# A change to a kernel

A Trainium2 kernel in raw Bass. Each change is traced through the code before it is run; then its result is given, and at the end why.

## The inputs

From the reference program:

~~~python
kernel_name = 'mk_gnn_preln_d2_gnn_r8_2e2e8d'
~~~

The reference program's inputs, by name, type and shape:

~~~text
x: float32 [6250, 160]
src: int32 [200000]
dst: int32 [200000]
edge_attr_3: float32 [200000, 3]
edge_attr_4: float32 [200000, 4]
edge_attr_64: float32 [200000, 64]
node_vec1: float32 [6250, 1]
L0_gnn_W_skip0: float32 [64, 96]
L0_gnn_W_skip1: float32 [32, 32]
L0_gnn_W_nl0: float32 [64, 64]
L0_gnn_W_nl1: float32 [32, 32]
L0_gnn_W_fc1: float32 [64, 64]
L0_gnn_W_fc2: float32 [64, 224]
L0_gnn_W_out_s: float32 [96, 96]
L0_gnn_W_out_v: float32 [128, 32]
L1_gnn_lin1_ws: float32 [64, 64]
L1_gnn_lin1_wv: float32 [32, 32]
L1_gnn_fc_w1: float32 [64, 64]
L1_gnn_fc_w2: float32 [64, 224]
L1_gnn_sc_ws: float32 [64, 96]
L1_gnn_sc_wv: float32 [32, 32]
L1_gnn_lin2_ws: float32 [96, 96]
L1_gnn_lin2_wv: float32 [128, 32]
~~~

## The kernel

This version passes the check below. Parts that the changes do not touch are left out, as marked.

~~~python
import numpy as np
import concourse.bass as bass
from concourse import mybir
from contextlib import ExitStack
FP32 = mybir.dt.float32
INT32 = mybir.dt.int32
ALU = mybir.AluOpType
ACT = mybir.ActivationFunctionType
AX = mybir.AxisListType
P = 125
NODES = 6250
EDGES = 200000
S_CH, V_CH = 64, 32
CH = S_CH + 3 * V_CH
# ... lines 15 to 17 left out
G = 8
GROUPS = EDGES // (P * G)
HID = 64
WCOLS = 224
MSG = 96 + 3 * 128
# ... lines 23 to 28 stand in the diff
ACC_ROWS = NODES + 2 * P
LANES = 128
WINDOW = 128
ZERO_PARTS = 6
ZERO_COLS = ACC_ROWS // P * OUT // ZERO_PARTS
MAPS = CH + OUT
# ... lines 35 to 37 left out
def bc(ap, axis, n):
    ap = ap.unsqueeze(axis)
    shape = list(ap.shape)
    shape[axis] = n
    return ap.to_broadcast(shape)
def due(n, least=1):
    return not isinstance(n, int) or n >= least
def loop(engine, first, end, body, peel=1):
    for i in range(first, first + peel):
        body(i)
    with engine.Fori(first + peel, end) as i:
        body(i)
def exists(i):
    return not isinstance(i, int) or i >= 0
class Phase:
    pass
def allocate(nc, ctx):
    k = Phase()
    def sb(name, shape, dt=FP32):
        return ctx.enter_context(nc.sbuf_tensor(name, shape, dt))
# ... lines 58 to 64 stand in the diff
    k.iota_row = sb("iota_row", [128, WINDOW])
    k.base = sb("base", [128, GROUPS])
    k.base_i = sb("base_i", [128, GROUPS], INT32)
    k.near_i = sb("near_i", [128, GROUPS, 2], INT32)
    k.near_rows = sb("near_rows", [128, GROUPS])
    k.moved = sb("moved", [128, GROUPS])
    k.narrow = sb("narrow", [128, 1], INT32)
# ... lines 72 to 79 left out
    k.banks = [ctx.enter_context(nc.psum_tensor(f"bank{n}", [128, BANK], FP32)) for n in range(8)]
    k.table = [nc.dram_tensor(f"table{l}", [NODES, CH], FP32).ap() for l in (0, 1)]
    k.x1 = nc.dram_tensor("x1", [P, NT * CH], FP32).ap()
    k.spans = nc.dram_tensor("spans", [GROUPS // 2, 8], FP32).ap()
    k.rhat = nc.dram_tensor("rhat", [P, GROUPS * G * 3], FP32).ap()
    k.acc = [[nc.dram_tensor(f"acc{l}_{n}", [ACC_ROWS, OUT], FP32).ap() for n in range(ACCS)]
# ... lines 86 to 90 left out
def zero_past_nodes(engine, k, layer):
    rows = k.acc[layer][0][NODES:ACC_ROWS, :].rearrange("(p t) c -> p (t c)", p=P)
    engine.dma_start(rows, k.zero[:, 0:2 * OUT]).then_inc(k.zeroed[layer], 16)
ZEROINGS = (ACCS - 1) * ZERO_PARTS + 1
def setup_phase(nc, k, w, ea3, attr, dst_col):
    ctx = ExitStack()
    with ctx:
        def sb(name, shape, dt=FP32):
            return ctx.enter_context(nc.sbuf_tensor(name, shape, dt))
        def sem(name):
            return ctx.enter_context(nc.semaphore(name))
# ... lines 102 to 108 left out
        PART = GROUPS // 2
        dst = sb("dst", [P, GROUPS, G], INT32)
        ends_p = sb("ends_p", [P, 8, PART])
        ends = sb("ends", [PART, 8])
        ends_row = sb("ends_row", [128, PART, 8])
# ... lines 114 to 119 left out
        iota_m = sb("iota_m", [128, 1])
        step = sb("step", [128, GROUPS])
        least_step = sb("least_step", [128, 1])
        fits = sb("fits", [128, 1])
        iota_ri = sb("iota_ri", [128, WINDOW], INT32)
        iota_pi = sb("iota_pi", [128, 1], INT32)
        iota_p = sb("iota_p", [128, 1])
        s_cleared, s_weights, s_attr = sem("cleared"), sem("weights"), sem("attr")
        s_ea = [sem(f"ea_in{c}") for c in range(CHUNKS)]
        s_sum, s_norm, s_step, s_unit, s_stored = (
            sem("sum_sq"), sem("norm"), sem("dve_step"), sem("unit"), sem("rhat_stored"))
        s_filled, s_mask = sem("filled"), sem("masks")
        s_dst, s_ends_p, s_ends_ps, s_ends, s_spans, s_row, s_last = (
            sem("dst_in"), sem("ends_p"), sem("ends_psum"), sem("ends"), sem("spans_out"), sem("ends_row"),
            sem("last"))
        block = ctx.enter_context(nc.Block())
        @block.sync
        def _(sp):
            sp.dma_start(dst[:, :, :].rearrange("p g j -> p (g j)"), dst_col).then_inc(s_dst, 16)
            for c in range(CHUNKS):
                sp.dma_start(ea[:, c, :], ea3[:, c * EC * 3:(c + 1) * EC * 3]).then_inc(s_ea[c], 16)
            sp.dma_start(k.attr_c[:, :], attr).then_inc(s_attr, 16)
            sp.wait_ge(s_cleared, 1)
            n = 0
            for l in (0, 1):
                a, b, fc1, fc2 = k.maps_a[l], k.maps_b[l], k.fc1[l], k.fc2[l]
                t0 = 128 + 96
                for to, of in (
                    (a[0:64, 0:64], w[l]["lin_s"]), (a[0:64, 128:224], w[l]["skip_s"]),
                    (a[64:96, 64:96], w[l]["lin_v"]), (a[96:128, 96:128], w[l]["lin_v"]),
# ... lines 150 to 159 left out
                ):
                    sp.dma_start(to, of).then_inc(s_weights, 16)
                    n += 1
                for half in (0, 64):
                    for to, of, size in ((W_SS, 0, 64), (W_SV, 64, 64), (W_VV, 128, 32),
                                         (W_DOT, 160, 32), (W_CROSS, 192, 32)):
                        sp.dma_start(fc2[half:half + 64, to:to + size],
                                     w[l]["fc2"][:, of:of + size]).then_inc(s_weights, 16)
                        n += 1
            sp.wait_ge(s_ends, 8)
            sp.dma_start(k.spans, ends[:, :]).then_inc(s_spans, 16)
            sp.wait_ge(s_spans, 16)
            sp.dma_start(ends_row[:, :, :].rearrange("p g e -> p (g e)"),
                         k.spans.rearrange("(o g) e -> o (g e)", o=1).to_broadcast([128, 4 * GROUPS])
                         ).then_inc(s_row, 16)
            for c in range(CHUNKS):
                sp.wait_ge(s_unit, c + 1)
                sp.dma_start(k.rhat[:, c * EC * 3:(c + 1) * EC * 3], ea[:, c, :]).then_inc(s_stored, 16)
            sp.wait_ge(s_stored, 16 * CHUNKS)
            sp.wait_ge(s_weights, 16 * n)
            sp.wait_ge(s_attr, 16)
        n_weights = 2 * (16 + 10)
        @block.gpsimd
        def _(pool):
            pool.iota(k.trash_i[:, :], pattern=[[0, 1]], base=NODES, channel_multiplier=1).then_inc(s_mask, 1)
# ... lines 185 to 196 stand in the diff
            for c in range(CHUNKS):
                act.wait_ge(s_sum, c + 1)
                if c:
# ... lines 200 to 202 left out
        def _(pe):
            pe.wait_ge(s_mask, 5)
            pe.wait_ge(s_ends_p, 8)
            for c in range(8):
                nc.tensor.transpose(k.banks[c][0:PART, 0:P], ends_p[:, c, :], k.ident[0:P, 0:P]).then_inc(s_ends_ps, 1)
        @block.vector
        def _(dve):
            nc.vector.memset(k.zero[:, :], 0.0)
            dve.wait_ge(s_dst, 16)
            halves_of = dst[:, :, :].rearrange("p g (h j) -> p (g h) j", h=2)
            for c in range(8):
                lo = PART * (c % 4)
                nc.vector.tensor_reduce(ends_p[:, c, :], halves_of[:, lo:lo + PART, :], AX.X,
                                        ALU.min if c < 4 else ALU.max).then_inc(s_ends_p, 1)
            for l in (0, 1):
                for weights in (k.maps_a[l], k.maps_b[l], k.fc1[l], k.map_q[l], k.map_yz[l]):
                    last = nc.vector.memset(weights[:, :], 0.0)
            last.then_inc(s_cleared, 1)
            steps = 0
            for c in range(CHUNKS):
                v = ea[:, c, :].rearrange("p (e i) -> p e i", i=3)
                dve.wait_ge(s_ea[c], 16)
                nc.vector.tensor_tensor(sq[:, :], ea[:, c, :], ea[:, c, :], ALU.mult).then_inc(s_step, 1)
                dve.wait_ge(s_step, 2 * c + 1)
                nc.vector.tensor_reduce(ss[:, :], sq[:, :].rearrange("p (e i) -> p e i", i=3), AX.X,
                                        ALU.add).then_inc(s_sum, 1)
                dve.wait_ge(s_norm, c + 1)
                nc.vector.reciprocal(inv[:, :], nrm[:, :]).then_inc(s_step, 1)
                dve.wait_ge(s_step, 2 * c + 2)
# ... lines 232 to 237 stand in the diff
                dve.wait_ge(s_ends_ps, c + 1)
                nc.vector.tensor_reduce(ends[:, c:c + 1], k.banks[c][0:PART, 0:P], AX.X,
                                        ALU.min if c < 4 else ALU.max).then_inc(s_ends, 1)
            dve.wait_ge(s_row, 16)
            dve.wait_ge(s_last, 1)
            by_half = ends_row[:, :, :].rearrange("p (g h) e -> p e g h", h=2)
            least, greatest = by_half[:, 0:4, :, :], by_half[:, 4:8, :, :]
            def parts(x):
                return x.rearrange("p (e g) -> p e g", e=4)
            def near_parts(x):
                return x.rearrange("p (e g h) -> p e g h", e=4, h=2)
            nc.vector.tensor_scalar(iota_m[0:NEAR, :], iota_p[0:NEAR, :], 0.0, None, ALU.add)
            nc.vector.tensor_scalar(iota_m[NEAR:128, :], iota_p[NEAR:128, :], -float(NEAR), None,
                                    ALU.add).then_inc(s_last, 1)
            nc.vector.tensor_tensor(parts(k.base[:, :]), least[:, :, :, 0], least[:, :, :, 1], ALU.min)
# ... lines 253 to 257 left out
            dve.wait_ge(s_last, 2)
            for h in (0, 1):
                rows = slice(NEAR * h, NEAR * (h + 1))
                last = nc.vector.tensor_scalar(parts(k.near_rows[rows, :]), least[rows, :, :, h],
                                               float(NODES - NEAR), iota_m[rows, 0:1], ALU.min, ALU.add)
            last.then_inc(s_last, 1)
            dve.wait_ge(s_last, 3)
            nc.vector.tensor_tensor(span[:, :], greatest_of[:, :], k.base[:, :], ALU.subtract)
            nc.vector.tensor_reduce(near_widest[:, :], near_span[:, :], AX.X, ALU.max).then_inc(s_last, 1)
            dve.wait_ge(s_last, 4)
# ... lines 268 to 271 left out
            nc.vector.tensor_reduce(widest[:, :], span[:, :], AX.X, ALU.max).then_inc(s_last, 1)
            dve.wait_ge(s_last, 5)
            nc.vector.tensor_scalar(k.moved[:, :], step[:, :], -1.0, iota_p[:, 0:1], ALU.mult, ALU.add)
            nc.vector.tensor_reduce(least_step[:, :], step[:, :], AX.X, ALU.min)
            nc.vector.scalar_tensor_tensor(fits[:, :], widest[:, :], float(WINDOW), near_fits[:, :], ALU.is_lt,
                                           ALU.mult).then_inc(s_last, 1)
            dve.wait_ge(s_last, 6)
            nc.vector.scalar_tensor_tensor(k.narrow[:, :], least_step[:, :], 0.0, fits[:, :], ALU.is_ge, ALU.mult)
            dve.wait_ge(s_weights, 16 * n_weights)
# ... lines 281 to 300 left out
def node_phase(nc, k, phase, x_in, x_out):
    combine, project = phase > 0, phase < 2
    ctx = ExitStack()
    with ctx:
        def sb(name, shape, dt=FP32):
            return ctx.enter_context(nc.sbuf_tensor(f"nodes{phase}_{name}", shape, dt))
        def sem(name):
            return ctx.enter_context(nc.semaphore(f"n{phase}_{name}"))
# ... lines 309 to 328 left out
        if project:
            std_ready, table_stored, skip_stored = sem("std_ready"), sem("table_stored"), sem("skip_stored")
            transposed, hT_ready, mapped, maps_ready = (
                sem("transposed"), sem("hT_ready"), sem("mapped"), sem("maps_ready"))
        last = phase - 1
# ... lines 334 to 352 left out
        def _(sp):
            def program(copies):
                def load(n, b):
                    sp.dma_start(x[b][:, :, :].rearrange("p t c -> p (t c)"),
                                 x_in[:, bass.ds(n * (NB * CH), NB * CH)]).then_inc(in_dma[b], 16)
                    for a in range(copies):
                        sums = k.acc[last][a][0:NODES, :].rearrange("(p t) c -> p (t c)", p=P)
# ... lines 360 to 375 left out
        def _(dve):
            def program(copies):
                def both(i):
                    for b in (0, 1):
# ... lines 380 to 382 left out
                        if combine:
# ... lines 384 to 400 left out
                            for c in range(3):
                                lo = S_CH + V_CH * c
                                ins = nc.vector.tensor_tensor(
# ... lines 404 to 438 left out
        def _(act):
# ... lines 440 to 448 left out
            def maps_out(n):
# ... lines 450 to 453 left out
                for t in range(NB):
# ... lines 455 to 458 left out
                    if phase == 1:
                        by_node = k.attr_c[:, bass.ds(n * NB + t, 1)]
                        nc.scalar.activation(maps[:, t, 0:128], bank[0:P, 0:128], ACT.Copy, scale=by_node)
                        nc.scalar.activation(maps[:, t, 128:CH], bank[0:P, MAPS_A:MAPS_A + V_CH], ACT.Copy,
                                             scale=by_node)
# ... lines 464 to 502 left out
        if project:
            @block.tensor
            def _(pe):
                def step(n):
# ... lines 507 to 509 left out
                    for t in range(NB):
# ... lines 511 to 513 left out
                        ins = nc.tensor.transpose(k.banks[bank][0:V_CH, col:col + P], h[:, t, 128:CH],
                                                  k.ident[0:P, 0:P])
                    ins.then_inc(transposed, 1)
# ... lines 517 to 519 left out
                    for t in range(NB):
                        bank = k.banks[3 + t]
                        nc.tensor.matmul(bank[0:P, 0:MAPS_A], hT_a[:, t, :], maps_a[:, :], start=True, stop=True)
                        nc.tensor.matmul(bank[0:P, MAPS_A:MAPS], hT_b[:, t, :], maps_b[:, :], start=True,
                                         stop=True).then_inc(mapped, 1)
                loop(pe, 0, STEPS, step)
def edge_phase(nc, k, layer, ef, idx, idx_rows, keycol, keys, vec, e0=None):
    ctx = ExitStack()
    with ctx:
        def sb(name, shape, dt=FP32):
            return ctx.enter_context(nc.sbuf_tensor(f"e{layer}_{name}", shape, dt))
        def two(name, shape, dt=FP32):
            return [sb(f"{name}{b}", shape, dt) for b in (0, 1)]
        def sem(name):
            return ctx.enter_context(nc.semaphore(f"e{layer}_{name}"))
        def sems(name, n=2):
            return [sem(f"{name}{m}") for m in range(n)]
        ef_in = two("ef", [128, 4 * P])
        idx_in = two("idx", [LANES, G], INT32)
        key_in = two("key", [P, G], INT32)
        keyrow = two("keyrow", [P, G, P], INT32)
        vec_in = two("vec", [P, G, 3])
        hid = two("hid", [128, 4 * P])
        wts = two("wts", [P, G, WCOLS])
        xg = two("xg", [LANES, G, CH])
        msg = two("msg", [P, G, MSG])
        same_in = two("same", [P, G, WINDOW])
        slot = two("slot", [LANES, G], INT32)
        outs = two("outs", [LANES, G, OUT])
        if layer == 1:
            e0_all = sb("e0_all", [P, GROUPS * G])
        qs = two("q", [P, G, S_CH])
        y = sb("y", [P, G, 3, V_CH])
# ... lines 553 to 563 stand in the diff
        by_e = sb("by_e", [P, G, 3, V_CH])
        if layer == 0:
            hot = two("hot", [2 * NEAR, G // 2 * P])
            xw = two("xw", [2 * NEAR, CH])
            row_of = two("row_of", [2 * NEAR, G // 2 * P], INT32)
        fc1, fc2 = k.fc1[layer], k.fc2[layer]
        out_s, out_v = k.out_s[layer], k.out_v[layer]
        same = [x[:, :, :].rearrange("p g e -> p (g e)")[:, 0:G * P].rearrange("p (g e) -> p g e", e=P)
                for x in same_in]
        agg_sb = two("agg_sb", [128, MSG])
        winT = two("winT", [128, 4, WINDOW])
        win_outs = two("win_outs", [WINDOW, OUT])
        moved_in = two("moved_in", [WINDOW, WINDOW])
        relative = sb("relative", [P, G])
        hid_ps = k.banks[0]
        w_ps, turned_ps, mapped_ps, sums_ps, x_ps = k.banks[1:3], k.banks[3:5], k.banks[5], k.banks[6], k.banks[7]
        agg_ps = k.banks[3:5]
        win_T_ps, win_out_ps = k.banks[5], k.banks[6]
        indexed, features, loaded, gathered = sems("indexed"), sems("features"), sems("loaded"), sems("gathered")
        keyed = sems("keyed")
# ... lines 584 to 590 stand in the diff
        if layer == 0:
            hot_ready = sem("hot_ready")
            x_psum, x_ready = sem("x_psum"), sem("x_ready")
            rows_in, window_in = sems("rows_in"), sems("window_in")
        added = [sems(f"added{b}_", G) for b in (0, 1)]
        passed, went_on, lanes_set = sem("passed"), sem("went_on"), sem("lanes_set")
        win_added = [added[0][0], added[1][0]]
        win_agg = [added[0][1], added[1][1]]
        moved_ready = added[0][2]
        summed = [added[0][3], added[1][3]]
        q_ready, spread = slotted, finished
        if layer == 1:
            e0_in = sem("e0_in")
        level, side_level = sem("level"), sem("side_level")
        LAST = GROUPS // 2 - 1
# ... lines 606 to 614 left out
        def pair(i, b, q):
            return i * 8 + (4 * b + q)
        def rounds(i, b, r):
            return (i * 2 + b) * len(X_ROUNDS) + r
        def before(i, b):
            return (i, 0) if b else (i - 1, 1)
        @block.sync
        def _(sp):
            def program(x_window, windowed):
                def load_early(i, b):
                    g = i * 2 + b
                    if not x_window:
                        if due(i):
                            sp.wait_ge(gathered[b], i * (16 * G))
                        sp.dma_start(idx_in[b][0:P, :], idx[:, bass.ds(g * G, G)]).then_inc(indexed[b], 16)
                    if due(i):
                        sp.wait_ge(hid_psum[b], i)
                    sp.dma_start(ef_in[b][:, :], ef[bass.ds(g * 128, 128), :]).then_inc(features[b], 16)
                def load_vectors(i, b):
                    g = i * 2 + b
                    if windowed:
                        if due(i):
                            sp.wait_ge(messages[b], i)
                        sp.dma_start(key_in[b][:, :], keycol[:, bass.ds(g * G, G)]).then_inc(keyed[b], 16)
                        if due(i):
                            sp.wait_ge(spread, i * 2 + (b - 1))
# ... lines 641 to 647 stand in the diff
                    g, b = i * 2 + (b - 1), 1 - b
# ... lines 649 to 655 stand in the diff
                    if due(i):
                        sp.wait_ge(hot_ready, i * 2 + (b - 1))
                    for h in (0, 1):
                        lo = h * (G // 2 * P)
# ... lines 660 to 662 left out
                def load_window(i, b):
                    if due(i):
                        sp.wait_ge(x_psum, (i * 2 + (b - 1)) * len(X_ROUNDS))
                        sp.sem_inc(went_on, 1)
                    for h in (0, 1):
                        first = sp.value_load(k.near_i[0:1, bass.ds(i * 2 + b, 1), h:h + 1]
                                              .rearrange("p g h -> p (g h)"), min_val=0, max_val=NODES - NEAR)
                        sp.dma_start(xw[b][h * NEAR:(h + 1) * NEAR, :],
                                     k.table[layer][bass.ds(first, NEAR), :]).then_inc(window_in[b], 16)
                def store_window(i, b):
                    sp.wait_ge(sums_ready, i * 2 + (b + 1))
# ... lines 674 to 679 left out
                    first = sp.value_load(k.base_i[0:1, bass.ds(i * 2 + b, 1)], min_val=0, max_val=NODES - 1)
# ... lines 681 to 712 left out
                if windowed:
# ... lines 714 to 716 left out
                    for b in (0, 1):
                        sp.wait_ge(win_added[b], (LAST + 1) * 16)
# ... lines 719 to 722 left out
        def _(pool):
            def program(x_window, windowed):
# ... lines 725 to 728 left out
                def before_gathers(i, b):
                    pool.wait_ge(indexed[b], (i + 1) * 16)
                    if due(i):
                        pool.wait_ge(messages[b], i)
                    pool.sem_inc(passed, 1)
                def scatter(i, b, j):
                    if isinstance(i, int) and i + b + j == 0:
# ... lines 736 to 743 stand in the diff
                        pool.wait_ge(added[0][j + G - ACCS], (i + 1) * 16)
                    else:
                        if due(i):
                            pool.wait_ge(added[1][j + G - ACCS], i * 16)
                    pool.sem_inc(passed, 1)
                    pool.indirect_dma_start(k.acc[layer][j % ACCS],
                                            bass.IndirectOffsetOnAxis(ap=slot[b][:, j:j + 1], axis=0),
                                            outs[b][:, j, :], None, compute_op=ALU.add).then_inc(added[b][j], 16)
# ... lines 752 to 776 left out
                for b in (0, 1):
                    for j in range(G):
                        pool.wait_ge(added[b][j], (LAST + 1) * 16)
            choose(pool, program)
        @block.tensor
        def _(pe):
            def program(x_window, windowed):
# ... lines 784 to 799 left out
                def weights(i, b, q):
# ... lines 801 to 826 left out
                def turn(i, b, q):
                    if q == 0:
                        pe.wait_ge(messages[b], i + 1)
                    if due(i) or b or q:
                        pe.wait_ge(turned_ready, pair(i, b, q) * 2)
                    for j in (0, 1):
                        for c, (lo, size) in enumerate(((0, 96), (96, 128), (224, 128))):
                            ins = nc.tensor.transpose(turned_ps[j][0:size, c * P:(c + 1) * P],
                                                      msg[b][:, 2 * q + j, lo:lo + size], k.ident[0:P, 0:P])
                        ins.then_inc(turned_psum, 1)
                def map_pair(i, b, q):
                    pe.wait_ge(turned_ready, pair(i, b, q) * 2 + 2)
                    if due(i) or b or q:
                        pe.wait_ge(mapped_ready, pair(i, b, q))
                    for j in (0, 1):
# ... lines 842 to 845 left out
                        ins = nc.tensor.matmul(to[:, 160:224], turned[j][:, 2, :], k.map_yz[layer][:, :],
                                               start=True, stop=True)
                    ins.then_inc(mapped_psum, 1)
                def sum_pair(i, b, q):
                    if q == 0:
                        pe.wait_ge(finished, i * 2 + (b + 1))
# ... lines 852 to 859 stand in the diff
                    if j == 0:
                        pe.wait_ge(messages[b], i + 1)
                        pe.wait_ge(spread, i * 2 + (b + 1))
                        if due(i):
                            pe.wait_ge(win_agg[b], i)
                    ins = nc.tensor.matmul(agg_ps[b][:, 0:MSG], same_in[b][:, j, :], msg[b][:, j, :],
                                           start=j == 0, stop=j == G - 1)
                    if j == G - 1:
                        ins.then_inc(summed[b], 1)
                def transposes(i, b):
                    pe.wait_ge(win_agg[b], i + 1)
                    if due(i) or b:
                        pe.wait_ge(turned_ready, i * 2 + b)
                    for c in range(4):
                        lo = 0 if c == 0 else 96 + 128 * (c - 1)
                        ins = nc.tensor.transpose(win_T_ps[:, c * WINDOW:(c + 1) * WINDOW],
                                                  agg_sb[b][:, lo:lo + 128], k.ident[:, :])
                    ins.then_inc(turned_psum, 1)
                def map_window(i, b):
                    pe.wait_ge(turned_ready, i * 2 + (b + 1))
                    if due(i) or b:
                        pe.wait_ge(sums_ready, i * 2 + b)
# ... lines 882 to 888 left out
                    for c in range(3):
                        lo = 96 + V_CH * c
                        ins = nc.tensor.matmul(win_out_ps[:, lo:lo + V_CH], winT[b][:, 1 + c, :], out_v[:, :],
                                               start=False, stop=c == 2)
                    ins.then_inc(sums_psum, 1)
                def windows(i, b, next_weights):
                    last = before(i, b)
# ... lines 896 to 903 left out
                def pairs(i, b, next_hidden, next_weights):
                    one = before(i, b)
                    two = before(*one)
                    for q in range(4):
                        last = (i, b, q - 1) if q else (*one, 3)
# ... lines 909 to 926 left out
                def slot(i, b, ahead_too=True):
# ... lines 928 to 953 left out
        def _(act):
            def program(x_window, windowed):
                def hidden(i, b):
# ... lines 957 to 959 left out
                    else:
                        nc.scalar.activation(hid[b][:, :], hid_ps[:, 0:4 * P], ACT.Silu,
                                             scale=HID ** -0.5).then_inc(hid_ready[b], 1)
                def weights(i, b, q):
# ... lines 964 to 967 left out
                    first = 2 * q if x_window else G // 2 * (q % 2) + 2 * (q // 2)
                    to = wts[b][:, first:first + 2, :]
                    of = w_ps[q % 2][0:P, 0:2 * WCOLS].rearrange("p (j w) -> p j w", j=2)
                    if layer == 1:
                        for j in (0, 1):
                            nc.scalar.activation(to[:, j, 0:W_SV], of[:, j, 0:W_SV], ACT.Copy,
                                                 scale=e0_all[:, bass.ds((i * 2 + b) * G + (first + j), 1)])
                        to, of = to[:, :, W_SV:WCOLS], of[:, :, W_SV:WCOLS]
                    nc.scalar.activation(to, of, ACT.Copy).then_inc(w_ready[q % 2], 1)
                def spread_q(i, b, tiles):
                    if 0 in tiles:
                        act.wait_ge(q_ready, i * 2 + (b + 1))
                    for j in tiles:
                        for c in range(3):
                            lo = 96 + 128 * c
                            ins = nc.scalar.activation(msg[b][:, j, lo:lo + S_CH], qs[b][:, j, :], ACT.Copy,
                                                       scale=vec_in[b][:, j, c:c + 1])
                    if G - 1 in tiles:
                        ins.then_inc(spread, 1)
                def x_out(i, b, r):
                    tiles = X_ROUNDS[r]
                    act.wait_ge(x_psum, rounds(i, b, r) + 1)
                    nc.scalar.activation(xg[b][0:P, tiles[0]:tiles[-1] + 1, :].rearrange("p j c -> p (j c)"),
                                         x_ps[0:P, 0:len(tiles) * CH], ACT.Copy).then_inc(x_ready, 1)
                def turned_out(i, b, q):
                    if due(i) or b or q:
                        act.wait_ge(mapped_psum, pair(i, b, q))
                    for j in (0, 1):
                        act.wait_ge(turned_psum, pair(i, b, q) * 2 + (j + 1))
                        nc.scalar.activation(turned[j][0:96, 0, :], turned_ps[j][0:96, 0:P], ACT.Copy)
                        nc.scalar.activation(turned[j][:, 1:3, :].rearrange("c m e -> c (m e)"),
                                             turned_ps[j][:, P:3 * P], ACT.Copy).then_inc(turned_ready, 1)
                def mapped_out(i, b, q):
                    if due(i):
                        act.wait_ge(sums_psum, pair(i - 1, b, q) + 1)
                    act.wait_ge(mapped_psum, pair(i, b, q) + 1)
                    nc.scalar.activation(
                        mapped[b][:, 2 * q:2 * q + 2, 0:224],
                        mapped_ps[0:P, :].rearrange("p (j c) -> p j c", j=2)[:, :, 0:224],
                        ACT.Copy).then_inc(mapped_ready, 1)
                def sums_out(i, b, q):
                    if due(i):
                        act.wait_ge(added[b][2 * q], i * 16)
# ... lines 1011 to 1018 stand in the diff
                        nc.scalar.activation(agg_sb[b][:, :], agg_ps[b][:, 0:MSG], ACT.Copy).then_inc(win_agg[b], 1)
                    def transposed_out():
                        act.wait_ge(turned_psum, i * 2 + (b + 1))
                        nc.scalar.activation(winT[b][:, :, :].rearrange("c m e -> c (m e)"), win_T_ps[:, :],
                                             ACT.Copy).then_inc(turned_ready, 1)
                    def rows_out():
                        act.wait_ge(sums_psum, i * 2 + (b + 1))
                        if due(i):
                            act.wait_ge(win_added[b], i * 16)
                        nc.scalar.activation(win_outs[b][:, :], win_out_ps[:, 0:OUT],
                                             ACT.Copy).then_inc(sums_ready, 1)
                    return window_out, transposed_out, rows_out
                def windows(i, b, next_weights, next_spread=True):
                    last = before(i, b)
# ... lines 1033 to 1040 left out
                def pairs(i, b, next_hidden, next_weights):
                    one = before(i, b)
                    two = before(*one)
                    for q in range(4):
                        last = (i, b, q - 1) if q else (*one, 3)
# ... lines 1046 to 1070 left out
                def slot(i, b, ahead_too=True):
# ... lines 1072 to 1097 left out
        def _(dve):
            def program(x_window, windowed):
                tt = nc.vector.tensor_tensor
# ... lines 1101 to 1107 left out
                def moved_of(i, b):
                    if due(i):
                        dve.wait_ge(sums_psum, i * 2 + (b - 1))
                    nc.vector.tensor_scalar(moved_in[b][:, :], k.iota_row[:, :],
                                            k.moved[:, bass.ds(i * 2 + b, 1)], None,
                                            ALU.is_equal).then_inc(moved_ready, 1)
                def products(i, b, last):
                    n = i * 2 + b
                    def reached(l):
                        dve.wait_ge(level, n * 3 + l)
# ... lines 1118 to 1130 left out
                    if windowed:
# ... lines 1132 to 1136 left out
                        tt(qs[b][:, :, :], W[:, :, W_SV:W_DOT], X[:, :, 0:S_CH], ALU.mult).then_inc(q_ready, 1)
# ... lines 1138 to 1144 left out
                    tt(MV[:, :, :, 0:32], V, bc(W[:, :, W_VV:W_SV], 2, 3), ALU.mult).then_inc(level, 1)
                    if x_window and not last:
                        hot_of(i + 1, b)
                    reached(1)
                    tt(cross[:, :, 2:5:2, :], bc(y[:, :, 0, :], 2, 2), bc(e[:, :, 1:3], 3, V_CH), ALU.mult)
                    tt(cross[:, :, 1:4:2, :], bc(y[:, :, 2, :], 2, 2), bc(e[:, :, 0:2], 3, V_CH), ALU.mult)
                    tt(cross[:, :, 0, :], y[:, :, 1, :], bc(e[:, :, 2], 2, V_CH), ALU.mult)
                    tt(cross[:, :, 5, :], y[:, :, 1, :], bc(e[:, :, 0], 2, V_CH), ALU.mult)
                    ins = tt(dd[:, :, :], d[:, :, 0, :], d[:, :, 1, :], ALU.add)
                    ins.then_inc(level, 1)
                    if windowed:
                        tt(same_in[b][:, :, :], bc(k.iota_row[0:P, :], 1, G), bc(relative[:, :], 2, WINDOW),
                           ALU.is_equal)
                    reached(2)
                    tt(dd[:, :, :], dd[:, :, :], d[:, :, 2, :], ALU.add).then_inc(level, 1)
                    tt(MV[:, :, :, 32:64], cross[:, :, 0:3, :], cross[:, :, 3:6, :], ALU.subtract)
# ... lines 1161 to 1199 stand in the diff
                        if windowed:
                            if exists(before(i, b)[0]):
                                moved_of(*before(i, b))
                            continue
# ... lines 1204 to 1216 stand in the diff
                if x_window:
                    hot_of(0, 0)
                    hot_of(0, 1)
                loop(dve, 0, LAST, both, peel=2)
                both(LAST, last=True)
                if windowed:
# ... lines 1223 to 1230 stand in the diff
        "lin_v": "L0_gnn_W_nl1", "fc1": "L0_gnn_W_fc1", "fc2": "L0_gnn_W_fc2",
        "out_s": "L0_gnn_W_out_s", "out_v": "L0_gnn_W_out_v"},
    1: {"skip_s": "L1_gnn_sc_ws", "skip_v": "L1_gnn_sc_wv", "lin_s": "L1_gnn_lin1_ws",
# ... lines 1234 to 1236 left out
def build(nc, t, out):
    ctx = ExitStack()
    with ctx:
        k = allocate(nc, ctx)
        w = {l: {name: t[full] for name, full in _WEIGHTS[l].items()} for l in (0, 1)}
        setup_phase(nc, k, w, t["ea3"], t["attr"], t["dst_col"])
# ... lines 1243 to 1280 left out
~~~

## The check

Each version is built for the chip and then run in the instruction-level simulator with its race detector on. The run must end, and the outputs must be finite and agree with the reference within bounds. A version can fail by a data race, a semaphore race, a deadlock, NaN or inf, wrong values, a read of memory that it has not written, or a refusal by the build. The simulator fills memory that was never written with NaN and refuses most reads of bytes that still belong to an earlier tile. The race detector takes semaphore waits and drains, with what follows from them, as order. Queue order serves between TensorE's matmuls and transposes, except in the row-tile case below; on another engine it does not order a compute instruction's write after an earlier compute instruction's read, whatever the distance. It also counts as data races, when nothing orders them, two engines on one PSUM bank and 32-partition quadrant, reads included; two matmuls from different row tiles of one tiling mode into one bank and quadrant; and two Pool instructions in which different Q7 cores both read or both write the same 16 partitions, the cores being counted from each operand's start partition. A wait on an engine's compute instruction covers its earlier compute instructions. Most reads of SBUF or PSUM bytes last written under another tensor's name are refused, padding included.

## Change 1, to the kernel above

~~~diff
--- before.py
+++ after.py
@@ -23,6 +23,7 @@
 OUT = 96 + 3 * V_CH
 FEATS = 352
 ROW = 256
+SUMS = 2 * 97
 X_ROUNDS = ((4, 5), (6, 7), (0, 1), (2, 3))
 NEAR = 64
 ACCS = 4
@@ -58,7 +59,8 @@
     k.zero = sb("zero", [P, ZERO_COLS])
     k.zeroed = [ctx.enter_context(nc.semaphore(f"zeroed{l}")) for l in (0, 1)]
     k.ident = sb("ident", [128, 128])
-    k.earlier = sb("earlier", [P, P])
+    k.falling = sb("falling", [P, 1])
+    k.limit = sb("limit", [P, 1])
     k.trash_i = sb("trash_i", [LANES, 1], INT32)
     k.trash = sb("trash", [LANES, 1])
     k.attr_c = sb("attr_c", [P, NT])
@@ -185,12 +187,11 @@
             pool.iota(iota_ri[:, :], pattern=[[1, WINDOW]], base=0, channel_multiplier=0).then_inc(s_mask, 1)
             pool.iota(iota_pi[:, :], pattern=[[0, 1]], base=0, channel_multiplier=1).then_inc(s_mask, 1)
             pool.memset(k.ident[:, :], 0.0).then_inc(s_filled, 1)
-            pool.memset(k.earlier[:, :], 1.0).then_inc(s_filled, 1)
-            pool.wait_ge(s_filled, 2)
+            pool.iota(k.falling[:, :].bitcast(INT32), pattern=[[0, 1]], base=(127 + 62) << 23,
+                      channel_multiplier=-(1 << 23)).then_inc(s_mask, 1)
+            pool.wait_ge(s_filled, 1)
             pool.affine_select(out=k.ident[:, :], in_=k.ident[:, :], compare_op=ALU.not_equal, fill=1.0,
                                base=0, pattern=[[-1, 128]], channel_multiplier=1).then_inc(s_mask, 1)
-            pool.affine_select(out=k.earlier[:, :], in_=k.earlier[:, :], compare_op=ALU.is_gt, fill=0.0,
-                               base=0, pattern=[[-1, P]], channel_multiplier=1).then_inc(s_mask, 1)
             pool.wait_ge(s_mask, 5)
         @block.scalar
         def _(act):
@@ -232,6 +233,7 @@
                 nc.vector.tensor_tensor(v, v, bc(inv[:, :], 2, 3), ALU.mult).then_inc(s_unit, 1)
             dve.wait_ge(s_mask, 5)
             nc.vector.tensor_copy(k.trash[:, :], k.trash_i[:, :])
+            nc.vector.tensor_scalar(k.limit[:, :], k.falling[:, :], 2.5, None, ALU.mult)
             nc.vector.tensor_copy(k.iota_row[:, :], iota_ri[:, :])
             nc.vector.tensor_copy(iota_p[:, :], iota_pi[:, :]).then_inc(s_last, 1)
             for c in range(8):
@@ -553,11 +555,9 @@
         d = sb("d", [P, G, 3, V_CH])
         dd = sb("dd", [P, G, V_CH])
         cross = sb("cross", [P, G, 6, V_CH])
-        masked = sb("masked", [P, G, P])
-        count = sb("count", [P, G])
-        away = sb("away", [P, G])
+        mass = two("mass", [P, G])
+        away = two("away", [P, G])
         move = sb("move", [P, G])
-        target = sb("target", [P, G], INT32)
         turned = two("turned", [128, 3, P])
         mapped = two("mapped", [P, G, ROW])
         kept = two("kept", [P, G, 3])
@@ -584,7 +584,7 @@
         hid_psum, hid_ready = sems("hid_psum"), sems("hid_ready")
         messages = sems("messages")
         w_psum, w_ready = sems("w_psum"), sems("w_ready")
-        slotted, finished = sem("slotted"), sem("finished")
+        slotted, finished, keys_used, kept_move = sem("slotted"), sem("finished"), sem("keys_used"), sem("kept_move")
         turned_psum, turned_ready = sem("turned_psum"), sem("turned_ready")
         mapped_psum, mapped_ready = sem("mapped_psum"), sem("mapped_ready")
         sums_psum, sums_ready = sem("sums_psum"), sem("sums_ready")
@@ -641,7 +641,7 @@
                     else:
                         first = isinstance(i, int) and (i, b) == (1, 0)
                         if due(i):
-                            sp.wait_ge(slotted, 1 if first else i * 2 + (b - 2))
+                            sp.wait_ge(keys_used, 1 if first else i * 2 + (b - 2))
                     sp.dma_start(vec_in[b][:, :, :].rearrange("p g a -> p (g a)"),
                                  vec[:, bass.ds(g * (G * 3), G * 3)]).then_inc(loaded[b], 16)
                 def load_keys(i, b):
@@ -649,7 +649,7 @@
                     col = keycol[:, bass.ds(g * G, G)]
                     row = keys[bass.ds(g, 1), :].to_broadcast([P, G * P])
                     if due(g, 2):
-                        sp.wait_ge(slotted, g - 1)
+                        sp.wait_ge(keys_used, g - 1)
                     sp.dma_start(keyrow[b][:, :, :].rearrange("p g e -> p (g e)"), row).then_inc(keyed[b], 16)
                     sp.dma_start(key_in[b][:, :], col).then_inc(keyed[b], 16)
                 def load_rows(i, b):
@@ -736,8 +736,8 @@
                         if layer == 0:
                             pool.wait_ge(k.zeroed[0], 16 * ZEROINGS)
                         pool.wait_ge(lanes_set, 1)
-                    if j % 2 == 0:
-                        pool.wait_ge(sums_ready, pair(i, b, j // 2) + 1)
+                    if j == 0:
+                        pool.wait_ge(slotted, i * 2 + (b + 1))
                     if j >= ACCS:
                         pool.wait_ge(added[b][j - ACCS], (i + 1) * 16)
                     elif b:
@@ -852,8 +852,8 @@
                     if due(i) or b or q:
                         pe.wait_ge(sums_ready, pair(i, b, q))
                     for j in (0, 1):
-                        row = mapped[b][:, 2 * q + j, :].rearrange("p (h c) -> p h c", h=2)[:, :, 0:96]
-                        ins = nc.tensor.matmul(sums_ps[0:P, j * OUT:(j + 1) * OUT], same[b][:, 2 * q + j, :],
+                        row = mapped[b][:, 2 * q + j, :].rearrange("p (h c) -> p h c", h=2)[:, :, 0:97]
+                        ins = nc.tensor.matmul(sums_ps[0:P, j * SUMS:(j + 1) * SUMS], same[b][:, 2 * q + j, :],
                                                row, start=True, stop=True)
                     ins.then_inc(sums_psum, 1)
                 def agg_window(i, b, j):
@@ -1011,8 +1011,10 @@
                     if due(i):
                         act.wait_ge(added[b][2 * q + 1], i * 16)
                     act.wait_ge(sums_psum, pair(i, b, q) + 1)
-                    nc.scalar.activation(outs[b][0:P, 2 * q:2 * q + 2, :].rearrange("p j c -> p (j c)"),
-                                         sums_ps[0:P, 0:2 * OUT], ACT.Copy).then_inc(sums_ready, 1)
+                    sums = sums_ps[0:P, 0:2 * SUMS].rearrange("p (j h c) -> p j h c", j=2, h=2)
+                    nc.scalar.activation(mass[b][:, 2 * q:2 * q + 2], sums[:, :, 1, 96], ACT.Copy)
+                    nc.scalar.activation(outs[b][0:P, 2 * q:2 * q + 2, :].rearrange("p j (h c) -> p j h c", h=2),
+                                         sums[:, :, :, 0:96], ACT.Copy).then_inc(sums_ready, 1)
                 def window_steps(i, b):
                     def window_out():
                         act.wait_ge(summed[b], i + 1)
@@ -1161,39 +1163,29 @@
                     reached(3)
                     tt(M[:, :, 64:96], dd[:, :, :], W[:, :, W_DOT:W_CROSS], ALU.mult).then_inc(messages[b], 1)
                 def finish(i, b):
-                    for j in range(G):
-                        if due(i):
-                            dve.wait_ge(added[b][j], i * 16)
-                    dve.wait_ge(slotted, i * 2 + (b + 1))
-                    nc.vector.tensor_copy(slot[b][0:P, :], target[:, :])
                     dve.wait_ge(mapped_ready, pair(i, b, 4))
                     part = mapped[b][:, :, 96:128]
                     vectors = mapped[b][:, :, 128:224].rearrange("p g (c m) -> p g c m", c=3)
                     tt(by_e[:, :, :, :], bc(part, 2, 3), bc(kept[b][:, :, :], 3, V_CH),
                        ALU.mult).then_inc(side_level, 1)
-                    dve.wait_ge(side_level, (i * 2 + b) * 4 + 4)
+                    dve.wait_ge(side_level, i * 2 + (b + 1))
                     tt(vectors, vectors, by_e[:, :, :, :], ALU.add).then_inc(finished, 1)
-                def rows_to_add(i, b):
-                    n = i * 2 + b
-                    def reached(l):
-                        dve.wait_ge(side_level, n * 4 + l)
-                    S, keys_c = same[b], key_in[b][:, :]
+                def same_keys(i, b):
+                    keys_c = key_in[b][:, :]
                     dve.wait_ge(keyed[b], (i + 1) * 32)
                     if due(i):
                         dve.wait_ge(sums_psum, pair(i - 1, b, 4))
-                    tt(S[:, :, :], keyrow[b][:, :, :], bc(keys_c, 2, P), ALU.is_equal).then_inc(side_level, 1)
-                    reached(1)
-                    for j in range(G):
-                        nc.vector.tensor_tensor_reduce(
-                            out=masked[:, j, :], in0=S[:, j, :], in1=k.earlier[:, :], scale=1.0,
-                            scalar=0.0, op0=ALU.mult, op1=ALU.add, accum_out=count[:, j:j + 1])
-                    nc.vector.tensor_scalar(away[:, :], keys_c, -1.0, k.trash[0:P, 0:1],
-                                            ALU.mult, ALU.add).then_inc(side_level, 1)
-                    reached(2)
-                    nc.vector.scalar_tensor_tensor(move[:, :], count[:, :], 1.0, away[:, :],
-                                                   ALU.min, ALU.mult).then_inc(side_level, 1)
-                    reached(3)
-                    tt(target[:, :], move[:, :], keys_c, ALU.add).then_inc(slotted, 1)
+                    tt(same[b][:, :, :], keyrow[b][:, :, :], bc(keys_c, 2, P), ALU.is_equal)
+                    nc.vector.tensor_scalar(away[b][:, :], keys_c, -1.0, k.trash[0:P, 0:1],
+                                            ALU.mult, ALU.add).then_inc(keys_used, 1)
+                def slots(i, b):
+                    dve.wait_ge(sums_ready, pair(i, b, 4))
+                    dve.wait_ge(keys_used, i * 2 + (b + 1))
+                    nc.vector.scalar_tensor_tensor(move[:, :], mass[b][:, :], k.limit[:, 0:1], away[b][:, :],
+                                                   ALU.is_lt, ALU.mult).then_inc(kept_move, 1)
+                    dve.wait_ge(kept_move, i * 2 + (b + 1))
+                    nc.vector.tensor_scalar(slot[b][0:P, :], move[:, :], -1.0, k.trash[0:P, 0:1],
+                                            ALU.mult, ALU.add).then_inc(slotted, 1)
                 def both(i, last=False):
                     for b in (0, 1):
                         products(i, b, last)
@@ -1204,13 +1196,18 @@
                         if exists(i - 1):
                             finish(i - 1, b)
                         nc.vector.tensor_copy(kept[b][:, :, :], vec_in[b][:, :, :])
-                        if exists(before(i, b)[0]):
-                            rows_to_add(*before(i, b))
+                        one = before(i, b)
+                        three = before(*before(*one))
+                        if exists(three[0]):
+                            slots(*three)
+                        if exists(one[0]):
+                            same_keys(*one)
                 for b in (0, 1):
                     if not x_window:
                         nc.vector.memset(idx_in[b][:, :], 0)
                     if not windowed:
                         nc.vector.memset(outs[b][:, :, :], 0.0)
+                        nc.vector.tensor_copy(mapped[b][:, :, 224:225], bc(k.falling[:, :], 1, G))
                         nc.vector.tensor_copy(slot[b][:, :], k.trash[:, :].to_broadcast([LANES, G]))
                 ins = nc.vector.memset(win_outs[1][:, :], 0.0)
                 ins.then_inc(lanes_set, 1)
@@ -1223,8 +1220,11 @@
                     moved_of(LAST, 1)
                 else:
                     finish(LAST, 0)
-                    rows_to_add(LAST, 1)
+                    slots(LAST - 1, 1)
+                    same_keys(LAST, 1)
                     finish(LAST, 1)
+                    slots(LAST, 0)
+                    slots(LAST, 1)
             choose(dve, program)
 _WEIGHTS = {
     0: {"skip_s": "L0_gnn_W_skip0", "skip_v": "L0_gnn_W_skip1", "lin_s": "L0_gnn_W_nl0",
~~~

### Trace

1. The hunks, in order.
- A new `SUMS = 194` gives each j a stride in `sums_ps`.
- `k.earlier` goes; `k.falling` and `k.limit`, both [P,1], arrive.
- Pool drops one memset and one affine_select and adds an int32 iota into `falling`. The `s_filled` wait becomes 1.
- DVE computes `limit = 2.5 * falling`.
- `masked`, `count` and `target` go; `mass` and `away` become pairs; `move` stays single.
- Semaphores `keys_used` and `kept_move` are new.
- Two SP waits move from `slotted` to `keys_used`.
- Pool's scatter waits on `slotted` at j == 0.
- The sums matmul takes 97 columns per half.
- ACT writes `mass` and `outs` from the new layout.
- `finish` loses the `added` and `slotted` waits and the slot copy. `rows_to_add` splits into `same_keys` and `slots`.
- `mapped[..., 224]` is initialised, and the tail is rewritten.

2. Are the mask counts right? `s_mask` receives trash_i, iota_ri, iota_pi, falling and the ident select, which is 5, as waited. `s_filled` gets one memset and 1 is waited. In `falling`, 189<<23 = 1585446912 fits int32. Partition p holds exponent 189-p, so the float is 2^(62-p); p = 124 gives 2^-62. DVE waits `s_mask` 5 before it forms `limit`. Both tensors are written under their own names.

3. Does the arithmetic decide "first of its key"? Without an earlier match, mass is below 2·2^(62-p), which is under 2.5·2^(62-p), so `is_lt` gives 1. With an earlier match, mass is at least 3·2^(62-p), so it gives 0. Then `move = flag * (trash - key)` and `slot = trash - move`: the key for the first, trash otherwise. Node numbers stay below 6376, exact in fp32. The largest mass is under 2^63, so nothing overflows.

4. Do the columns line up? A mapped row of 256 splits into two halves of 128; `0:97` takes columns 0..96 and 128..224. Column 224 is outside `mapped_out`'s `0:224` and `finish`'s `128:224`, so the initial copy survives. PE waits `finished`, a later DVE instruction, before it reads it. The two j outputs occupy 388 of 512 fp32 words in one bank. `sums[:, :, 1, 96]` is the falling sum. Column 96 of the first half is a finite value that nothing reads afterwards.

5. Is the key buffer freed correctly? In iteration n = 2i+b, DVE runs `same_keys` for n-1, so `keys_used` reaches n. `load_keys` for g waits g-1, which is `same_keys(g-2)` done. `key_in` is read only there on this path. `load_vectors(i,b)` waits 2i+b-2. That instruction follows the `kept` copy of (i-1,b), and a wait on it covers that copy. The (1,0) case uses 1, which is `same_keys(0,0)`, issued after the copy of (0,1).

6. Slot and mass reuse, now that `finish` no longer waits on `added`. `slots(m)` waits `sums_ready` for all four pairs of m. ACT's `sums_out` waits `added[b][2q]` and `added[b][2q+1]` of m-2 before each of those. So the scatters that read the old `slot[b]` have completed. The ACT write of `mass[b]` for m comes after a scatter of m-2, which waited `slotted` and so follows the read of the old mass. Both orders hold.

7. Does `away[b]` suffer a write after read on DVE? In iteration n, `slots(n-3)` reads it and `same_keys(n-1)` rewrites the same parity. Between them stands `dve.wait_ge(kept_move, ...)`, on the reading instruction itself. That closes it.

8. And `move`, which is single? `slots(m)` writes `move`, waits `kept_move`, then `tensor_scalar` reads `move` and increments `slotted`. DVE no longer waits on `slotted` on this path. The next `slots` must therefore be ordered after that read by something else. In a middle trip, iteration n+1 first runs `products`, whose `reached(3)` waits on a `level` increment issued after the read; `finish` waits `side_level` likewise. The loop is safe.

9. The tail by hand, with L = LAST. `finish(L,0)` waits `side_level` 2L+1. `slots(2L-1)` reads `move`. `same_keys(L,1)` raises `keys_used` to 2L+2. `finish(L,1)` waits `side_level` 2L+2, issued after that read, so `slots(L,0)` may write `move`. `slots(L,0)` then issues its `tensor_scalar` reading `move`, with `slotted` becoming 2L+1. `slots(L,1)` follows directly. Its waits are `sums_ready` pair(L,1,4) and `keys_used` 2L+2, and then `scalar_tensor_tensor` writes all of `move`.

10. Does either wait cover the read in `slots(L,0)`? `keys_used` 2L+2 was raised before `finish(L,1)`, hence before the read. `sums_ready` comes from ACT, behind `sums_psum` and behind `added[1]` at L*16, which are scatters of (L-1,1). Those scatters need `slotted` only up to 2L. PE's `sum_pair(L,1)` needs `finished` 2L+2, also earlier than the read. Nothing waited on carries `slotted` 2L+1. The `kept_move` wait inside `slots(L,1)` comes after the write. By the check's rule, DVE queue order does not order a write after an earlier read. The Trainium skill's Vector page likewise describes DRAIN as a start-to-start gap, not a data fence. The two accesses to the same [P,G] bytes of `move` are therefore unordered.

11. Is that tail executed? It is the `else` of `if windowed`. `choose` and its flags are in lines left out. `x_window` and `windowed` are separate arguments, and the hot buffers exist only for layer 0. That suggests at least one layer runs unwindowed, though the printed lines do not prove it.

12. A deadlock? `slots(m)` runs in iteration m+3, after `products(m+3)`, and Pool's scatter(m) now waits for it. Were Pool to queue scatter(m) ahead of the gathers for m+3, a cycle would arise. That order is in lines 752 to 776, left out, so no finding rests on it.

13. Weighing: the values and the loop's semaphores trace correctly. The tail's two consecutive `slots` calls reuse `move` with no wait on `slotted` between them, on every schedule of the unwindowed path. The hidden Pool order is a lesser doubt. The forecast is a data race on `move` between the last two `slots`.

Verdict before the run: it fails with a data race (chance of passing: 14 in 100).

### Result

The version failed with a data race.

~~~text
RaceCondition: Single-core race (core 0)
WRITE(e0_move) without proper synchronization with prior op READ(e0_move) which is DVE instruction #4377, but this WRITE is only synchronized with DVE instructions through #4376.
Prior Instruction I-6339 : DVE TensorScalarPtr wait:S[e0_kept_move]>=199 out=[dt.int32@e0_slot0_set:[[8, 125], [1, 8]]] in=[dt.float32@e0_move_set:[[8, 125], [1, 8]], -1, dt.float32@trash_set:[[1, 125], [1, 1]]] op0=AluOpType.mult reverse0=False op1=AluOpType.add reverse1=False apply_transpose=False is_tensor_scalar_addr=False is_scalar_tensor_tensor=False is_tensor_tensor_scan=False negate_second_output=False  update:S[e0_slotted]++1
Current Instruction I-6342 : DVE TensorScalarPtr wait:S[e0_keys_used]>=200 out=[dt.float32@e0_move_set:[[8, 125], [1, 8]]] in=[dt.float32@e0_mass1_set:[[8, 125], [1, 8]], dt.float32@limit_set:[[1, 125], [1, 1]], dt.float32@e0_away1_set:[[8, 125], [1, 8]]] op0=AluOpType.is_lt reverse0=False op1=AluOpType.mult reverse1=False apply_transpose=False is_tensor_scalar_addr=False is_scalar_tensor_tensor=True is_tensor_tensor_scan=False negate_second_output=False  update:S[e0_kept_move]++1
~~~

## Trying a fix

Step 10 found this fault. I-6339 (#4377, waiting `kept_move` 199) is `slots(LAST, 0)` reading `e0_move`; I-6342 is `slots(LAST, 1)` overwriting it after `keys_used` 200, ordered only through #4376. Missing is a wait on the read's own `slotted` increment, 199, before the write.

~~~diff
--- before.py
+++ after.py
@@ -1180,4 +1180,6 @@
                                             ALU.mult, ALU.add).then_inc(keys_used, 1)
                 def slots(i, b):
+                    if due(i) or b:
+                        dve.wait_ge(slotted, i * 2 + b)
                     dve.wait_ge(sums_ready, pair(i, b, 4))
                     dve.wait_ge(keys_used, i * 2 + (b + 1))
~~~

Each `slots(m)` now waits until `slotted` reaches m, which the reading instruction of `slots(m-1)` raises earlier in the DVE queue, so every reuse of `move` is ordered and the wait cannot deadlock. The first call skips it. No tile or semaphore is added. `away`, `mass` and `slot` already have ordered reuse. The remaining risk is a later fault in the second layer or in the outputs, hidden by the early stop; that seems small. Chance of passing: 88 in 100.

The patched version stopped with an error in the simulator.

~~~text
RuntimeError: Attempt to wait on semaphore #121 n2_dve_done but uncleared and last updated by ends_row
~~~

### A second try, on top of the first

The run shows the first fault gone: no race on `move` is reported, and the stop comes in `node_phase` 2. The message says semaphore #121, waited on as `n2_dve_done`, was last updated as setup's `ends_row` and never cleared, so its number was handed out twice. Change 1 set this off: `keys_used` and `kept_move` add two semaphores in each edge phase, four in all; likely the unused numbers ran out. A repair must return to the earlier count. `slots` can raise `slotted` twice: `move` of m at 2m+1, `slot` at 2m+2. On `side_level`, DVE's order gives `same_keys(m)` 2m+1 and `finish(m)` 2m+2, tail included. These keep the awaited instructions; clearing semaphores would touch lines left out.

~~~diff
--- before.py
+++ after.py
@@ -585,5 +585,5 @@
         messages = sems("messages")
         w_psum, w_ready = sems("w_psum"), sems("w_ready")
-        slotted, finished, keys_used, kept_move = sem("slotted"), sem("finished"), sem("keys_used"), sem("kept_move")
+        slotted, finished = sem("slotted"), sem("finished")
         turned_psum, turned_ready = sem("turned_psum"), sem("turned_ready")
         mapped_psum, mapped_ready = sem("mapped_psum"), sem("mapped_ready")
@@ -642,5 +642,5 @@
                         first = isinstance(i, int) and (i, b) == (1, 0)
                         if due(i):
-                            sp.wait_ge(keys_used, 1 if first else i * 2 + (b - 2))
+                            sp.wait_ge(side_level, 1 if first else i * 4 + (2 * b - 5))
                     sp.dma_start(vec_in[b][:, :, :].rearrange("p g a -> p (g a)"),
                                  vec[:, bass.ds(g * (G * 3), G * 3)]).then_inc(loaded[b], 16)
@@ -650,5 +650,5 @@
                     row = keys[bass.ds(g, 1), :].to_broadcast([P, G * P])
                     if due(g, 2):
-                        sp.wait_ge(keys_used, g - 1)
+                        sp.wait_ge(side_level, g * 2 - 3)
                     sp.dma_start(keyrow[b][:, :, :].rearrange("p g e -> p (g e)"), row).then_inc(keyed[b], 16)
                     sp.dma_start(key_in[b][:, :], col).then_inc(keyed[b], 16)
@@ -738,5 +738,5 @@
                         pool.wait_ge(lanes_set, 1)
                     if j == 0:
-                        pool.wait_ge(slotted, i * 2 + (b + 1))
+                        pool.wait_ge(slotted, i * 4 + (2 * b + 2))
                     if j >= ACCS:
                         pool.wait_ge(added[b][j - ACCS], (i + 1) * 16)
@@ -1169,5 +1169,5 @@
                     tt(by_e[:, :, :, :], bc(part, 2, 3), bc(kept[b][:, :, :], 3, V_CH),
                        ALU.mult).then_inc(side_level, 1)
-                    dve.wait_ge(side_level, i * 2 + (b + 1))
+                    dve.wait_ge(side_level, i * 4 + (2 * b + 2))
                     tt(vectors, vectors, by_e[:, :, :, :], ALU.add).then_inc(finished, 1)
                 def same_keys(i, b):
@@ -1178,13 +1178,13 @@
                     tt(same[b][:, :, :], keyrow[b][:, :, :], bc(keys_c, 2, P), ALU.is_equal)
                     nc.vector.tensor_scalar(away[b][:, :], keys_c, -1.0, k.trash[0:P, 0:1],
-                                            ALU.mult, ALU.add).then_inc(keys_used, 1)
+                                            ALU.mult, ALU.add).then_inc(side_level, 1)
                 def slots(i, b):
                     if due(i) or b:
-                        dve.wait_ge(slotted, i * 2 + b)
+                        dve.wait_ge(slotted, i * 4 + 2 * b)
                     dve.wait_ge(sums_ready, pair(i, b, 4))
-                    dve.wait_ge(keys_used, i * 2 + (b + 1))
+                    dve.wait_ge(side_level, i * 4 + (2 * b + 1))
                     nc.vector.scalar_tensor_tensor(move[:, :], mass[b][:, :], k.limit[:, 0:1], away[b][:, :],
-                                                   ALU.is_lt, ALU.mult).then_inc(kept_move, 1)
-                    dve.wait_ge(kept_move, i * 2 + (b + 1))
+                                                   ALU.is_lt, ALU.mult).then_inc(slotted, 1)
+                    dve.wait_ge(slotted, i * 4 + (2 * b + 1))
                     nc.vector.tensor_scalar(slot[b][0:P, :], move[:, :], -1.0, k.trash[0:P, 0:1],
                                             ALU.mult, ALU.add).then_inc(slotted, 1)
~~~

Each edge phase again creates as many semaphores as in the passing kernel, so `n2_dve_done` should receive its former number. Every rewritten wait names the same DVE instruction as before: with 2L+1 as the last group, `slotted` ends at 4L+4 and `side_level` at 4L+4, and no wait exceeds these. A wait on `slotted` or `side_level` in a left-out line of the unwindowed path would miscount; that is unlikely. Wrong outputs remain possible but improbable. Chance of passing: 86 in 100.

The patched version passed the check.

The second run no longer reports the race on `move`, and the third, which passed, bears out the combined counts on `slotted` and `side_level`; the patched version was not run on a chip. The patch cures both faults. It gives up the separate `keys_used` and `kept_move` counters. For the race alone, a `slotted` wait between the last two `slots` calls would also have served. "A repair must return to the earlier count" is unproven: no run tried saving fewer than four.

## Why change 1 failed

The deciding rule is the check's: off TensorE, queue order does not order a compute instruction's write after an earlier compute instruction's read. In the passing kernel two of the things that protected `move` were these: the next `finish` waited `slotted`, raised by the instruction that read it, and the `reached` waits in `rows_to_add` covered instructions issued after that read. Change 1 dropped both, and its tail calls `slots` twice in a row with no other wait between that covers the read.

The second fault has its own rule: semaphores are a fixed stock, 256 per NeuronCore by the Trainium skill's overview, and the simulator refuses a wait on a number that comes back uncleared. The message shows that #121 was handed out twice; that the unused numbers had run out is inferred, since the lines that hand out numbers are not printed.

Whether a chip is harmed by the race stays open: the Vector page's measurement is of stale same-engine reads after writes, while this race is a write after a read.

The trace in hindsight. The forecast was right. Step 10 decided it, with step 9: it ran the tail by hand and found that no wait of the last `slots` covers the preceding read. Step 11 rested on the left-out `choose`; the e0 names and the race itself show that layer 0 runs the unwindowed tail. Step 12's doubt also rested on left-out lines; the patched version keeps Pool's order and its scatter still waits for `slots`, and it passes, so on the paths that ran that order closes no cycle. Step 1 listed the two new semaphores, but no step counted them over the phases, and that hid the second fault. The loop's reuse of `move` in step 8 drew no report before the tail.

To carry over. When a change drops a wait and adds back-to-back calls in a loop's tail, check each single scratch buffer there: the next write needs a wait or a drain that covers the last read, not only the wait on that read's producer. Count new semaphores over all phases as well.
